# A change to a kernel

A Trainium2 kernel in raw Bass. Each change is traced through the code before it is run; then its result is given, and at the end why.

## The inputs

From the reference program:

~~~python
kernel_name = 'mk_decoder_preln_d1_seqx_r8_a5c6de'
~~~

The reference program's inputs, by name, type and shape:

~~~text
x: float32 [64, 64, 128]
ctx_1024: float32 [64, 64, 128]
L0_attn_Wq: float32 [128, 128]
L0_attn_bq: float32 [128]
L0_attn_Wk: float32 [128, 128]
L0_attn_bk: float32 [128]
L0_attn_Wv: float32 [128, 128]
L0_attn_bv: float32 [128]
L0_attn_Wo: float32 [128, 128]
L0_attn_bo: float32 [128]
L0_xattn_igate_kernel: float32 [384, 4]
L0_xattn_igate_bias: float32 [4]
L0_xattn_fgate_kernel: float32 [384, 4]
L0_xattn_fgate_bias: float32 [4]
L0_xattn_rms_scale: float32 [32]
L0_ffn_wqkv: float32 [2, 128, 1536]
L0_ffn_q_scale: float32 [2, 64]
L0_ffn_k_scale: float32 [2, 64]
L0_ffn_wo: float32 [2, 512, 128]
L0_ffn_ln_g: float32 [2, 128]
L0_ffn_ln_b: float32 [2, 128]
L0_ffn_w1: float32 [2, 128, 682]
L0_ffn_b1: float32 [2, 682]
L0_ffn_w2: float32 [2, 341, 128]
L0_ffn_b2: float32 [2, 128]
~~~

## The kernel

This version passes the check below. Parts that the changes do not touch are left out, as marked.

~~~python
from contextlib import ExitStack
import numpy as np
import concourse.bass as bass
from concourse import mybir
F32 = mybir.dt.float32
F32R = mybir.dt.float32r
BF16 = mybir.dt.bfloat16
ALU = mybir.AluOpType
ACT = mybir.ActivationFunctionType
X_AXIS = mybir.AxisListType.X
P = 128
NSEQ, SEQ, D = 64, 64, 128
# ... lines 13 to 16 left out
GN = GT * P
GS = GN // SEQ
AH, AHD, WIN = 16, 8, 5
HALF = WIN // 2
PADSEQ = SEQ + 2 * HALF
MH, MHD = 4, 32
LH, LHD = 8, 64
INNER = LH * LHD
# ... lines 25 to 39 left out
def wait(eng, sem, n):
    if ahead(n):
        eng.wait_ge(sem, n)
def live(i, lag, n):
    return not isinstance(i, int) or 0 <= i - lag < n
# ... lines 45 to 64 left out
def apart(eng, sem):
    eng.sem_inc(sem, 1)
class Norm:
    def __init__(self, sb, sem, tag):
# ... lines 69 to 76 left out
        self.s_apart = sem(f"{tag}_apart")
def norm_stats(dve, nm, x, g):
# ... lines 79 to 81 left out
    apart(dve, nm.s_apart)
# ... lines 83 to 94 left out
def load_phase(nc, t, dram):
    with ExitStack() as ctx:
# ... lines 97 to 109 left out
        def _(act):
            n = 0
            for name in ("wq", "wk", "wv", "wo", "abias", "bo", "gate_q", "gate_k", "gate_v", "gate_bias",
# ... lines 113 to 129 left out
        def _(dve):
# ... lines 131 to 138 left out
            dve.tensor_tensor(t["gate_kv"][:], t["gate_k"][:], t["gate_v"][:], ALU.add).then_inc(s_kv, 1)
            dve.tensor_scalar(t["rms1"][:], t["rms"][:], 1.0, None, ALU.add).then_inc(s_kv, 1)
def window_attention(nc, t):
    with ExitStack() as ctx:
# ... lines 143 to 151 left out
        h = sb("a_h", [P, GT, D])
# ... lines 153 to 166 left out
        ps_qkv = ps("a_ps_qkv", [P, 3, GN])
        ps_score = ps("a_ps_score", [P, 512])
        ps_spread = ps("a_ps_spread", [P, 2, GN])
        ps_out = ps("a_ps_out", [P, GT, D])
# ... lines 171 to 175 left out
        s_pturned, s_pT = sem("a_probs_turned"), sem("a_pT_ready")
        s_spread, s_pv, s_acc = sem("a_probs_spread"), sem("a_pv_ready"), sem("a_sum_of_pv")
        s_out, s_res, s_bias = sem("a_out_done"), sem("a_residual_done"), sem("a_bias_added")
        eps = c("eps")[:, 0:1]
        maskb = c("winmask").unsqueeze(1).broadcast_to([P, GT, WIN * AH])
        N = GROUPS
# ... lines 182 to 184 left out
        def _(pe):
            def step(i, _):
                if live(i, 2, N):
# ... lines 188 to 191 left out
                    for j in range(GT):
                        for w in range(WIN):
                            at = (j * WIN + w) * AH
                            mm = pe.matmul(ps_score[:, at:at + AH], prod[:, w, j * P:(j + 1) * P], c("headsum"),
                                           start=True, stop=True)
                    mm.then_inc(s_sc, 1)
                if live(i, 3, N):
                    g = i - 3
                    pe.wait_ge(s_acc, 4 * (g + 1))
                    wait(pe, s_res, g)
                    for j in range(GT):
                        mm = pe.matmul(ps_out[:, j, :], attnT[:, j * P:(j + 1) * P], t["wo"][:, :],
                                       start=True, stop=True)
                    mm.then_inc(s_out, 1)
                if live(i, 1, N):
                    g = i - 1
                    pe.wait_ge(s_h, GT * (g + 1))
                    wait(pe, s_pT, g - 1)
                    for j in range(GT):
                        mm = pe.transpose(ps_turn[:, j * P:(j + 1) * P], h[:, j, :], c("ident"))
                    mm.then_inc(s_turned, 1)
                    pe.wait_ge(s_hT, g + 1)
                    wait(pe, s_v, g)
                    for n, w in enumerate(("wq", "wk", "wv")):
                        pe.matmul(ps_qkv[:, n, :], t[w][:, :], hT[:, :], start=True, stop=True).then_inc(s_qkv, 1)
                if live(i, 2, N):
# ... lines 218 to 221 left out
                    for j in range(GT):
                        mm = pe.transpose(ps_turn[0:WIN * AH, j * P:(j + 1) * P],
                                          pnorm[:, j, :, :].rearrange("p w h -> p (w h)"), c("ident"))
                    mm.then_inc(s_pturned, 1)
                    pe.wait_ge(s_pT, g + 1)
# ... lines 227 to 232 left out
        def _(act):
            act.preload_act_table_set("natural_log_exp_and_others")
            def step(i, _):
# ... lines 236 to 239 left out
                if live(i, 1, N):
# ... lines 241 to 246 left out
                    act.activation(q[:], ps_qkv[:, 0, :].rearrange("p (s t) -> p s t", t=SEQ), ACT.Identity,
                                   bias=t["abias"][:, 0:1]).then_inc(s_q, 1)
                    act.wait_ge(s_qkv, 3 * g + 2)
                    act.activation(kpad[:, :, HALF:HALF + SEQ],
                                   ps_qkv[:, 1, :].rearrange("p (s t) -> p s t", t=SEQ), ACT.Identity,
                                   bias=t["abias"][:, 1:2]).then_inc(s_k, 1)
                    act.wait_ge(s_qkv, 3 * g + 3)
                    act.activation(vpad[:, bass.ds(g * GS, GS), HALF:HALF + SEQ],
                                   ps_qkv[:, 2, :].rearrange("p (s t) -> p s t", t=SEQ), ACT.Identity,
                                   bias=t["abias"][:, 2:3]).then_inc(s_v, 1)
                if live(i, 2, N):
                    g = i - 2
                    act.wait_ge(s_pturned, g + 1)
                    act.activation(pT[:], ps_turn[0:WIN * AH, :], ACT.Copy).then_inc(s_pT, 1)
# ... lines 261 to 267 left out
        def _(dve):
            def step(i, _):
                if live(i, 2, N):
# ... lines 271 to 274 left out
                    dve.tensor_tensor(flat, ps_score[:, 0:GT * WIN * AH].rearrange("p (j x) -> p j x", j=GT), maskb,
                                      ALU.add).then_inc(s_masked, 1)
# ... lines 277 to 282 left out
                if live(i, 3, N):
# ... lines 284 to 286 left out
                    dve.tensor_tensor(group_rows(X, g), ps_out[:], group_rows(X, g), ALU.add).then_inc(s_res, 1)
                if live(i, 2, N):
                    g = i - 2
                    dve.wait_ge(s_exp, g + 1)
                    dve.tensor_reduce(ssum[:], prob[:].rearrange("p j w h -> p j h w"), X_AXIS,
                                      ALU.add).then_inc(s_sum, 1)
# ... lines 293 to 321 left out
        def _(pool):
            def step(i, _):
                if live(i, 1, N):
# ... lines 325 to 331 left out
                    pool.tensor_tensor(group_rows(X, g), group_rows(X, g),
                                       t["bo"][:].unsqueeze(1).broadcast_to([P, GT, D]), ALU.add).then_inc(s_bias, 1)
                if live(i, 2, N):
# ... lines 335 to 337 left out
                    for w in range(1, WIN):
# ... lines 339 to 341 left out
                        pool.tensor_tensor(sums[w - 1], pv[:, 0, :] if w == 1 else sums[w - 2], pv[:, w, :],
                                           ALU.add).then_inc(s_acc, 1)
            sweep(pool, N, LAG, 1, step)
def mlstm(nc, t, dram):
    with ExitStack() as ctx:
# ... lines 347 to 352 left out
        X, Y, c = t["X"], t["Y"], t["c"]
# ... lines 354 to 356 left out
        h = sb("b_h", [P, GT, D])
        ctx_in = sb("b_ctx", [P, 2, GT, D])
# ... lines 359 to 392 left out
        s_norm, s_neps, s_inv, s_ho, s_hsq, s_ms, s_lms, s_rms, s_hn, s_hr, s_x, s_y = (
            sem(f"b_{n}") for n in ("norm", "norm_eps", "inverse", "ho", "ho_squared", "meansquare", "log_ms",
                                    "rms", "hn_ready", "hr_ready", "x_updated", "y_ready"))
        s_apart, s_apart_pool = sem("b_apart"), sem("b_apart_pool")
        N, LAG = GROUPS, 3
# ... lines 398 to 410 left out
        def _(pe):
            def step(i, par):
                if live(i, 2, N):
# ... lines 414 to 416 left out
                    for b in range(2):
                        pe.matmul(ps_decay[:, b, :], c("sameseq"), spread[:, b * 8:(b + 1) * 8, :],
                                  start=True, stop=False)
                        mm = pe.matmul(ps_decay[:, b, :], t["ident16"][:], t["keyquery16"][:],
                                       start=False, stop=True)
                    mm.then_inc(s_mbc, 1)
                if live(i, 1, N):
# ... lines 424 to 430 left out
                    for j in range(GT):
                        mm = pe.transpose(ps_turn[:, 1, j * P:(j + 1) * P], ctx_in[:, 1 - par, j, :], c("ident"))
                    mm.then_inc(s_turned, 1)
                if live(i, 2, N):
                    g = i - 2
                    wait(pe, s_weight, 2 * g)
                    for j in range(GT):
                        for s in range(2):
                            mm = pe.matmul(ps_score[s * SEQ:(s + 1) * SEQ, j // 2, (j % 2) * 256:(j % 2) * 256 + 256],
                                           cT[:, par, j * P + s * SEQ:j * P + (s + 1) * SEQ],
                                           qdiag[:, par, 2 * j + s, :, :], start=True, stop=True)
                        if j % 2:
                            mm.then_inc(s_st, 1)
                if live(i, 1, N):
# ... lines 445 to 448 left out
                    for j in range(GT):
# ... lines 450 to 452 left out
                        mm = pe.matmul(ps_small[:, at:at + 2 * MH], cT[:, 1 - par, j * P:(j + 1) * P],
                                       t["gate_kv"][:], start=False, stop=True)
                    mm.then_inc(s_gate, 1)
                def output(tiles):
                    for j in tiles:
                        for hd in range(MH):
                            for s in range(2):
                                at = (j % 2) * MH * (MHD + 1) + hd * (MHD + 1)
                                mm = pe.matmul(ps_decay[s * SEQ:(s + 1) * SEQ, j // 2, at:at + MHD + 1],
                                               weight[s * SEQ:(s + 1) * SEQ, j * MH + hd, :],
                                               ctxpad[s * SEQ:(s + 1) * SEQ, par, j, hd, :], start=True, stop=True)
                    mm.then_inc(s_av, 1)
                if live(i, 2, N):
# ... lines 466 to 468 left out
                    apart(pe, s_apart)
# ... lines 470 to 476 left out
                if live(i, 1, N):
# ... lines 478 to 482 left out
                    apart(pe, s_apart)
# ... lines 484 to 536 left out
        def _(dve):
            def step(i, par):
                if live(i, 2, N):
# ... lines 540 to 542 left out
                    for b in range(2):
                        dve.tensor_tensor(decay_log[:, b * 8:(b + 1) * 8, :],
                                          ps_decay[:, b, :].rearrange("p (x t) -> p x t", t=SEQ),
                                          u[:, par, b * 8:(b + 1) * 8].unsqueeze(2).broadcast_to([P, 8, SEQ]),
                                          ALU.add).then_inc(s_dlog, 1)
# ... lines 548 to 560 left out
                if live(i, 1, N):
# ... lines 562 to 564 left out
                    dve.tensor_tensor(gate[:], ps_small[:, G0:G0 + GT * 2 * MH].rearrange("p (j x) -> p j x", j=GT),
                                      t["gate_bias"][:].unsqueeze(1).broadcast_to([P, GT, 2 * MH]),
                                      ALU.add).then_inc(s_gsb, 1)
# ... lines 568 to 581 left out
                    dve.tensor_tensor_scan(umaxT[:], c("seqstart")[0:GH, :], ps_small[0:GH, U0:U0 + P], 0.0,
                                           ALU.add, ALU.max).then_inc(s_scan, 1)
# ... lines 584 to 590 left out
                if live(i, 2, N):
# ... lines 592 to 598 left out
                    dve.tensor_scalar(norm_eps[:], norm[:], 1e-6, None, ALU.add).then_inc(s_neps, 1)
# ... lines 600 to 606 left out
                                          [P, 2, 8, MHD]), ALU.mult).then_inc(s_ho, 1)
                if live(i, 0, N):
                    wait(dve, s_turned, i)
                    norm_apply(dve, nm, lambda j: h[:, j, :], X, i, s_h)
                if live(i, 2, N):
                    g = i - 2
                    dve.wait_ge(s_hsq, g + 1)
                    wait(dve, s_lms, g)
                    dve.tensor_reduce(ms[:], hsq[:], X_AXIS, ALU.add).then_inc(s_ms, 1)
                if live(i, 3, N):
                    g = i - 3
                    dve.wait_ge(s_x, g + 1)
                    wait(dve, s_y, GT * g)
                    norm_stats(dve, ny, X, g)
                if live(i, 2, N):
                    g = i - 2
                    dve.wait_ge(s_rms, g + 1)
                    wait(dve, s_hr, g)
                    dve.tensor_tensor(hn[:], ho[:], rms[:].unsqueeze(2).broadcast_to([P, GH, MHD]),
                                      ALU.mult).then_inc(s_hn, 1)
                if live(i, 3, N):
                    g = i - 3
                    norm_apply(dve, ny, lambda j: Y[:, g * GT + j, :], X, g, s_y)
            sweep(dve, N, LAG, 2, step)
        @block.gpsimd
        def _(pool):
            def step(i, par):
                if live(i, 1, N):
                    g = i - 1
                    pool.wait_ge(s_ctx[1 - par], ctx_count(g, 1 - par))
                    wait(pool, s_av, 2 * (g - 1))
                    apart(pool, s_apart_pool)
                    pool.tensor_scalar(ctxpad[:, 1 - par, :, :, 0:MHD],
                                       ctx_in[:, 1 - par, :, :].rearrange("p j (h d) -> p j h d", d=MHD),
                                       1.0, None, ALU.mult).then_inc(s_pad, 1)
                    pool.wait_ge(s_umax, g + 1)
                    wait(pool, s_mbc, g)
                    pool.tensor_tensor(spread[:], c("negfold").unsqueeze(1).broadcast_to([P, GH, SEQ]),
                                       umax[:].unsqueeze(2).broadcast_to([P, GH, SEQ]), ALU.mult).then_inc(s_spread, 1)
                if live(i, 2, N):
                    g = i - 2
                    pool.wait_ge(s_hn, g + 1)
                    wait(pool, s_x, g)
                    pool.tensor_tensor(hr[:], hn[:], t["rms1"][:].unsqueeze(1).broadcast_to([P, GH, MHD]),
                                       ALU.mult).then_inc(s_hr, 1)
                    pool.wait_ge(s_hr, g + 1)
                    pool.tensor_tensor(group_rows(X, g), group_rows(X, g),
                                       hr[:].rearrange("p (j h) d -> p j (h d)", j=GT), ALU.add).then_inc(s_x, 1)
            sweep(pool, N, LAG, 2, step)
def causal_attention(nc, t, layer):
    with ExitStack() as ctx:
        def sb(name, shape, dt=F32):
            return ctx.enter_context(nc.sbuf_tensor(f"c{layer}_{name}", shape, dt))
        def ps(name, shape):
            return ctx.enter_context(nc.psum_tensor(f"c{layer}_{name}", shape, F32))
        phase_sems = Semaphores(nc)
        ctx.callback(phase_sems.clear)
        def sem(name):
            return phase_sems(f"c{layer}_{name}")
        Y, c = t["Y"], t["c"]
        wqkv, wo, qks = t["wqkv"][layer], t["lwo"][layer], t["qks"][layer]
        HT = LHD // 2
        w_hi, w_lo = sb("w_hi", [P, 3 * INNER], F32R), sb("w_lo", [P, 3 * INNER], F32R)
        costab, sintab = sb("costab", [P, 2, LHD]), sb("sintab", [P, 2, LHD])
        xin = sb("xin", [P, D])
        xT = sb("xT", [P, P])
        x_hi, x_lo = sb("x_hi", [P, P], F32R), sb("x_lo", [P, P], F32R)
        qk = sb("qk", [P, 2 * LH, LHD])
        sq = sb("sq", [P, 2 * LH, LHD])
        rcos, rsin = sb("rcos", [P, 2 * LH, LHD]), sb("rsin", [P, 2 * LH, LHD])
        rsum, rot = sb("rsum", [P, 2 * LH, LHD]), sb("rot", [P, 2 * LH, LHD])
        ss, ssc, lss, inv = (sb(n, [P, 2 * LH]) for n in ("ss", "ssc", "lss", "inv"))
        v = sb("v", [P, 4, INNER])
        qkT = sb("qkT", [P, 2 * LH // 2, P])
        smax, ssum, sinv = (sb(n, [P, LH]) for n in ("smax", "ssum", "sinv"))
        score, prob, pnorm = (sb(n, [P, LH, SEQ]) for n in ("score", "prob", "pnorm"))
        pT = sb("pT", [P, INNER])
        oT = sb("oT", [P, LH // 2, P])
        ps_qkv = ps("ps_qkv", [P, 3, INNER])
        ps_qkT = ps("ps_qkT", [P, 2, 512])
# ... lines 687 to 693 stand in the diff
        s_qkv, s_qk, s_v, s_sq, s_rcos, s_rsin = (sem(n) for n in ("qkv_done", "qk_ready", "v_ready", "sq_ready",
                                                                   "rcos_ready", "rsin_ready"))
        s_ss, s_ssc, s_lss, s_inv, s_rsum, s_rot = (sem(n) for n in ("ss_ready", "ss_clipped", "log_ss", "inv_ready",
                                                                     "rsum_ready", "rot_ready"))
        s_rturned, s_qkT, s_sc, s_max, s_sub, s_exp = (sem(n) for n in ("rot_turned", "qkT_ready", "scores_done",
                                                                        "max_ready", "shifted", "exp_ready"))
        s_sum, s_sinv, s_pn, s_pturned, s_pT, s_av, s_oT, s_y, s_res = (
            sem(n) for n in ("sum_ready", "sum_inverse", "probs_ready", "probs_turned", "pT_ready", "output_done",
                             "oT_ready", "y_done", "residual_done"))
        s_apart = sem("apart")
        N, LAG = TILES, 4
        block = ctx.enter_context(nc.Block())
        @block.tensor
        def _(pe):
            pe.wait_ge(s_whi, 1)
            pe.wait_ge(s_wlo, 1)
            def step(i, par):
                if live(i, 1, N):
# ... lines 712 to 720 stand in the diff
                        pe.matmul(ps_qkv[:, n, :], x_lo[:], w_hi[:, cols], start=False,
                                  stop=True).then_inc(s_qkv, 1)
                if live(i, 0, N):
# ... lines 724 to 735 stand in the diff
                    wait(pe, s_qkT, 2 * g)
                    for x in range(LH):
                        mm = pe.transpose(ps_qkT[:, x // 4, (x % 4) * P:(x % 4 + 1) * P],
                                          rot[:, 2 * x:2 * x + 2, :].rearrange("p s k -> p (s k)"), c("ident"))
                        if x % 4 == 3:
                            mm.then_inc(s_rturned, 1)
                if live(i, 3, N):
                    g = i - 3
                    pe.wait_ge(s_pn, g + 1)
                    pe.wait_ge(s_v, g + 3 if live(i, 1, N) else N)
                    for x in range(LH // 2):
                        mm = pe.transpose(ps_qkv[:, 2, x * P:(x + 1) * P],
                                          pnorm[:, 2 * x:2 * x + 2, :].rearrange("p s k -> p (s k)"), c("ident"))
                    mm.then_inc(s_pturned, 1)
# ... lines 750 to 759 stand in the diff
                                mm = pe.matmul(ps_score[e * SEQ:(e + 1) * SEQ, x * P + s * SEQ:x * P + (s + 1) * SEQ],
                                               qkT[e * LHD:(e + 1) * LHD, x, s * SEQ:(s + 1) * SEQ],
# ... lines 762 to 773 stand in the diff
                            for e in range(2):
                                mm = pe.matmul(bank[e * LHD:(e + 1) * LHD, x * SEQ:(x + 1) * SEQ],
                                               v[s * SEQ:(s + 1) * SEQ, (par - 3) % 4,
                                                 (2 * x + e) * LHD:(2 * x + e + 1) * LHD],
                                               pT[s * SEQ:(s + 1) * SEQ, x * P + e * SEQ:x * P + (e + 1) * SEQ],
                                               start=True, stop=True)
                    mm.then_inc(s_av, 1)
            sweep(pe, N, LAG, 4, step)
        @block.scalar
        def _(act):
            act.preload_act_table_set("natural_log_exp_and_others")
            act.wait_ge(s_zero, 1)
            def step(i, par):
                if live(i, 1, N):
                    g = i - 1
                    wait(act, s_rcos, g)
                    wait(act, s_rsin, 2 * g)
                    for n in range(2):
                        act.wait_ge(s_qkv, 3 * g + n + 1)
                        act.activation(qk[:, n * LH:(n + 1) * LH, :].rearrange("p h d -> p (h d)"), ps_qkv[:, n, :],
                                       ACT.Copy).then_inc(s_qk, 1)
                if live(i, 0, N):
                    act.wait_ge(s_xturned, i + 1)
                    wait(act, s_xlo, i)
                    act.activation(xT[0:D // 2, :], ps_xT[0:D // 2, :], ACT.Copy).then_inc(s_xT, 1)
                    act.activation(xT[D // 2:D, :].rearrange("p (s t) -> p s t", t=SEQ)[:, :, 1:SEQ],
                                   ps_xT[D // 2:D, :].rearrange("p (s t) -> p s t", t=SEQ)[:, :, 0:SEQ - 1],
                                   ACT.Copy).then_inc(s_xT, 1)
                if live(i, 1, N):
                    g = i - 1
                    act.wait_ge(s_qkv, 3 * (g + 1))
                    wait(act, s_av, g - 3)
                    act.activation(v[:, (par - 1) % 4, :], ps_qkv[:, 2, :], ACT.Copy).then_inc(s_v, 1)
                if live(i, 2, N):
                    g = i - 2
                    wait(act, s_sc, g)
                    for n in range(2):
                        act.wait_ge(s_rturned, 2 * g + n + 1)
                        act.activation(qkT[:, 4 * n:4 * n + 4, :].rearrange("p x t -> p (x t)"), ps_qkT[:, n, :],
                                       ACT.Copy).then_inc(s_qkT, 1)
                if live(i, 1, N):
                    g = i - 1
                    act.wait_ge(s_qk, 2 * (g + 1))
                    wait(act, s_ss, g)
                    act.activation(sq[:], qk[:], ACT.Square).then_inc(s_sq, 1)
                if live(i, 3, N):
                    g = i - 3
                    act.wait_ge(s_pturned, g + 1)
                    wait(act, s_av, g)
                    act.activation(pT[:], ps_qkv[:, 2, :], ACT.Copy).then_inc(s_pT, 1)
                if live(i, 1, N):
                    g = i - 1
                    act.wait_ge(s_ssc, g + 1)
                    act.activation(lss[:], ssc[:], ACT.Ln).then_inc(s_lss, 1)
                    act.wait_ge(s_lss, g + 1)
                    wait(act, s_rot, g)
                    act.activation(inv[:], lss[:], ACT.Exp, scale=-0.5).then_inc(s_inv, 1)
                if live(i, 3, N):
                    g = i - 3
                    act.wait_ge(s_av, g + 1)
                    wait(act, s_y, g)
                    for s, bank in ((0, ps_o0), (1, ps_o1)):
                        act.activation(oT[:, :, s * SEQ:(s + 1) * SEQ],
                                       bank[:, 0:LH // 2 * SEQ].rearrange("p (x t) -> p x t", t=SEQ),
                                       ACT.Copy).then_inc(s_oT, 1)
                if live(i, 2, N):
                    g = i - 2
                    act.wait_ge(s_sub, g + 1)
                    wait(act, s_pn, g)
                    act.activation(prob[:], score[:], ACT.Exp, scale=8.0).then_inc(s_exp, 1)
            sweep(act, N, LAG, 4, step)
        @block.vector
        def _(dve):
            cos, sin = c("rot")[:, 0:2 * LHD], c("rot")[:, 2 * LHD:4 * LHD]
            two = lambda a: a.rearrange("p (n d) -> p n d", d=LHD)
            dve.wait_ge(t["s_layers"], t["layers_loaded"])
            dve.tensor_tensor(costab[:], two(cos), qks[:], ALU.mult).then_inc(s_tab, 1)
            dve.tensor_tensor(sintab[:, :, 0:HT], two(sin)[:, :, 0:HT], qks[:, :, HT:LHD], ALU.mult).then_inc(s_tab, 1)
            dve.tensor_tensor(sintab[:, :, HT:LHD], two(sin)[:, :, HT:LHD], qks[:, :, 0:HT],
                              ALU.mult).then_inc(s_tab, 1)
            dve.memset(xT[:], 0.0).then_inc(s_zero, 1)
            dve.tensor_copy(w_hi[:], wqkv[:]).then_inc(s_whi, 1)
            dve.wait_ge(s_whi, 1)
            dve.tensor_tensor(w_lo[:], wqkv[:], w_hi[:].bitcast(F32), ALU.subtract).then_inc(s_wlo, 1)
            dve.wait_ge(s_tab, 3)
            def step(i, par):
                if live(i, 0, N):
                    wait(dve, s_xturned, i)
                    dve.tensor_copy(xin[:], Y[:, i, :]).then_inc(s_xin, 1)
                if live(i, 3, N):
                    g = i - 3
                    dve.wait_ge(s_exp, g + 1)
                    dve.tensor_reduce(ssum[:], prob[:], X_AXIS, ALU.add).then_inc(s_sum, 1)
                    dve.wait_ge(s_sum, g + 1)
                    wait(dve, s_pn, g)
                    dve.reciprocal(sinv[:], ssum[:]).then_inc(s_sinv, 1)
                if live(i, 1, N):
                    g = i - 1
                    dve.wait_ge(s_qk, 2 * (g + 1))
                    wait(dve, s_rsum, g)
                    heads = lambda a: a.rearrange("p (n h) d -> p n h d", n=2)
                    tab = lambda a: a.unsqueeze(2).broadcast_to([P, 2, LH, a.shape[-1]])
                    dve.tensor_tensor(heads(rcos[:]), heads(qk[:]), tab(costab[:]), ALU.mult).then_inc(s_rcos, 1)
# ... lines 877 to 886 stand in the diff
                    dve.tensor_copy(x_hi[:], xT[:]).then_inc(s_xhi, 1)
                    dve.wait_ge(s_xhi, i + 1)
                    dve.tensor_tensor(x_lo[:], xT[:], x_hi[:].bitcast(F32), ALU.subtract).then_inc(s_xlo, 1)
                if live(i, 1, N):
                    g = i - 1
                    dve.wait_ge(s_sq, g + 1)
                    dve.tensor_reduce(ss[:], sq[:], X_AXIS, ALU.add).then_inc(s_ss, 1)
                    dve.wait_ge(s_ss, g + 1)
                    wait(dve, s_lss, g)
                    dve.tensor_scalar(ssc[:], ss[:], 1e-24, None, ALU.max).then_inc(s_ssc, 1)
                if live(i, 2, N):
                    g = i - 2
                    dve.wait_ge(s_sc, g + 1)
                    flat = ps_score[:].rearrange("p (h k) -> p h k", k=SEQ)
                    dve.tensor_reduce(smax[:], flat, X_AXIS, ALU.max).then_inc(s_max, 1)
                    dve.wait_ge(s_max, g + 1)
# ... lines 903 to 908 stand in the diff
            def step(i, par):
                if live(i, 3, N):
                    g = i - 3
                    pool.wait_ge(s_sinv, g + 1)
                    wait(pool, s_pturned, g)
                    pool.tensor_tensor(pnorm[:], prob[:], sinv[:].unsqueeze(2).broadcast_to([P, LH, SEQ]),
                                       ALU.mult).then_inc(s_pn, 1)
                if live(i, 1, N):
                    g = i - 1
                    pool.wait_ge(s_rcos, g + 1)
                    pool.wait_ge(s_rsin, 2 * (g + 1))
                    wait(pool, s_rot, g)
                    pool.tensor_tensor(rsum[:], rcos[:], rsin[:], ALU.add).then_inc(s_rsum, 1)
                    pool.wait_ge(s_rsum, g + 1)
                    pool.wait_ge(s_inv, g + 1)
                    wait(pool, s_rturned, 2 * g)
                    pool.tensor_tensor(rot[:], rsum[:], inv[:].unsqueeze(2).broadcast_to([P, 2 * LH, LHD]),
                                       ALU.mult).then_inc(s_rot, 1)
            sweep(pool, N, LAG, 4, step)
def gated_ffn(nc, t, dram, layer):
    last = layer == DEPTH - 1
    with ExitStack() as ctx:
        def sb(name, shape, dt=F32):
            return ctx.enter_context(nc.sbuf_tensor(f"f{layer}_{name}", shape, dt))
        def ps(name, shape):
            return ctx.enter_context(nc.psum_tensor(f"f{layer}_{name}", shape, F32))
        phase_sems = Semaphores(nc)
        ctx.callback(phase_sems.clear)
        def sem(name):
            return phase_sems(f"f{layer}_{name}")
        X, Y, c = t["X"], t["Y"], t["c"]
        w1, w2, cols, b2 = t["w1"][layer], t["w2"][layer], t["ffncols"][layer], t["b2"][layer]
        H2 = D // 2
        nm = Norm(sb, sem, "n")
        w_hi, w_lo = sb("w_hi", [P, 2 * HID], F32R), sb("w_lo", [P, 2 * HID], F32R)
        h = sb("h", [P, GT, D])
        hT = sb("hT", [P, GN])
        h_hi, h_lo = sb("h_hi", [P, GN], F32R), sb("h_lo", [P, GN], F32R)
        gelu = sb("gelu", [P, 2, GN])
        act_in = sb("gated", [P, 3, GN])
        ps_shift = ps("ps_shift", [P, 512])
        ps_turn = ps("ps_turn", [P, GN])
        ps_a = ps("ps_a", [P, 2, GN])
        ps_g = ps("ps_g", [P, 2, GN])
        ps_out = ps("ps_out", [P, GT, D])
        s_whi, s_wlo = sem("w_hi_ready"), sem("w_lo_ready")
        s_shift, s_h, s_turned, s_hT, s_hhi, s_hlo = (sem(n) for n in ("shifted", "h_ready", "h_turned", "hT_ready",
                                                                       "h_hi_ready", "h_lo_ready"))
        s_a, s_g, s_gelu, s_gated, s_out, s_bias, s_bias2, s_res = (
            sem(n) for n in ("a_done", "g_done", "gelu_ready", "gated_ready", "out_done", "bias_added", "x_added",
                             "residual_done"))
        s_store = sem("stored")
        N, LAG = GROUPS, 2
        NCH = len(HCH)
        block = ctx.enter_context(nc.Block())
        if last:
            @block.sync
            def _(sp):
                def step(i, _):
                    if live(i, 2, N):
                        g = i - 2
                        sp.wait_ge(s_res, g + 1)
                        dst = dram["out"].rearrange("(t p) f -> p t f", p=P)
                        sp.dma_start(dst[:, bass.ds(g * GT, GT), :], group_rows(Y, g)).then_inc(s_store, 16)
                sweep(sp, N, LAG, 1, step)
                sp.wait_ge(s_store, 16 * N)
        @block.tensor
        def _(pe):
            pe.wait_ge(s_whi, 1)
            pe.wait_ge(s_wlo, 1)
            def step(i, _):
                if live(i, 1, N):
                    g = i - 1
                    pe.wait_ge(s_h, 2 * GT * (g + 1))
                    wait(pe, s_hT, g)
                    for j in range(GT):
                        mm = pe.transpose(ps_turn[:, j * P:(j + 1) * P], h[:, j, :], c("ident"))
                    mm.then_inc(s_turned, 1)
                if live(i, 2, N):
                    g = i - 2
                    pe.wait_ge(s_gated, NCH * (g + 1))
                    wait(pe, s_res, g)
                    for j in range(GT):
                        for n, m in enumerate(HCH):
                            mm = pe.matmul(ps_out[:, j, :], act_in[0:m, n, j * P:(j + 1) * P], w2[0:m, n, :],
                                           start=(n == 0), stop=(n == NCH - 1))
                    mm.then_inc(s_out, 1)
# ... lines 996 to 1006 left out
                if live(i, 0, N):
                    wait(pe, s_h, 2 * GT * i)
                    pe.matmul(ps_shift[:, 0:GT * H2], c("shift"), Y[:, bass.ds(i * GT, GT), H2:D],
# ... lines 1010 to 1030 left out
        def _(dve):
# ... lines 1032 to 1034 left out
            def step(i, _):
# ... lines 1036 to 1042 left out
                if live(i, 2, N):
# ... lines 1044 to 1046 left out
                    dve.tensor_tensor(group_rows(Y, g), ps_out[:], group_rows(Y, g), ALU.add).then_inc(s_res, 1)
                if live(i, 1, N):
                    g = i - 1
                    wait(dve, s_out, g)
                    for n, m in enumerate(HCH):
                        dve.wait_ge(s_a, NCH * g + n + 1)
                        dve.wait_ge(s_gelu, NCH * g + n + 1)
                        dve.scalar_tensor_tensor(out=act_in[0:m, n, :], in0=ps_a[0:m, n % 2, :],
                                                 scalar=cols[0:m, n:n + 1], in1=gelu[0:m, n % 2, :],
                                                 op0=ALU.add, op1=ALU.mult).then_inc(s_gated, 1)
                if live(i, 0, N):
                    wait(dve, s_h, 2 * GT * i)
                    dve.wait_ge(s_shift, i + 1)
                    for j in range(GT):
                        dve.bn_stats(nm.stats[:, j, 0:6], Y[:, i * GT + j, 0:H2]).then_inc(nm.s_stats, 1)
                        dve.bn_stats(nm.stats[:, j, 6:12], ps_shift[:, j * H2:(j + 1) * H2]).then_inc(nm.s_stats, 1)
                    dve.wait_ge(nm.s_stats, 2 * GT * (i + 1))
                    apart(dve, nm.s_apart)
# ... lines 1065 to 1068 left out
                    for j in range(GT):
                        for half, src in ((0, Y[:, i * GT + j, 0:H2]), (1, ps_shift[:, j * H2:(j + 1) * H2])):
# ... lines 1071 to 1074 left out
        def _(pool):
            def step(i, _):
                if live(i, 1, N):
                    g = i - 1
                    pool.wait_ge(s_h, 2 * GT * (g + 1))
                    pool.tensor_tensor(group_rows(Y, g), group_rows(Y, g),
                                       b2[:].unsqueeze(1).broadcast_to([P, GT, D]), ALU.add).then_inc(s_bias, 1)
                    if last:
                        pool.wait_ge(s_bias, g + 1)
                        pool.tensor_tensor(group_rows(Y, g), group_rows(Y, g), group_rows(X, g),
                                           ALU.add).then_inc(s_bias2, 1)
            sweep(pool, N, LAG, 1, step)
def build(nc, dram):
    with ExitStack() as ctx:
        def sb(name, shape, dt=F32):
            return ctx.enter_context(nc.sbuf_tensor(name, shape, dt))
        t = {"const": sb("const", [P, NCONST]), "X": sb("X", [P, TILES, D])}
        t["c"] = lambda name: t["const"][:, CONSTS[name][0]:CONSTS[name][1]]
        for name in ("wq", "wk", "wv", "wo"):
            t[name] = sb(name, [P, D])
        t["abias"] = sb("abias", [P, 3])
        t["bo"] = sb("bo", [P, D])
# ... lines 1097 to 1107 left out
        t["Y"] = sb("Y", [P, TILES, D])
        t["rms1"] = sb("rms1", [P, MHD])
        for name, shape in (("wqkv", [P, 3 * INNER]), ("lwo", [P, LH // 2, D]), ("qks", [P, 2, LHD]),
                            ("w1", [P, 2 * HID]), ("w2", [P, len(HCH), D]), ("ffncols", [P, 8]), ("b2", [P, D])):
# ... lines 1112 to 1152 left out
def kernel(**inputs):
# ... lines 1154 to 1160 left out
    ins = {
        "x": arr("x").reshape(TOKENS, D), "ctx": arr("ctx_1024").reshape(TOKENS, D), "const": const,
        "winspread": spread,
        "wq": arr("L0_attn_Wq").T, "wk": arr("L0_attn_Wk").T, "wv": arr("L0_attn_Wv").T, "wo": arr("L0_attn_Wo").T,
# ... lines 1165 to 1168 left out
    ins["gate_q"], ins["gate_k"], ins["gate_v"] = gates[:D], gates[D:2 * D], gates[2 * D:]
# ... lines 1170 to 1172 left out
    for layer in range(DEPTH):
# ... lines 1174 to 1181 left out
        ins[f"lwo{layer}"] = arr("L0_ffn_wo")[layer].reshape(LH // 2, P, D).transpose(1, 0, 2)
# ... lines 1183 to 1185 left out
        ins[f"w2{layer}"] = np.concatenate([w2, np.zeros((len(HCH) * P - HID, D), np.float32)]).reshape(
            len(HCH), P, D).transpose(1, 0, 2)
# ... lines 1188 to 1195 left out
    dram["out"] = nc.dram_tensor("out", [TOKENS, D], F32, kind="ExternalOutput").ap()
    build(nc, dram)
    r = run_bass_kernel_spmd(nc, [arrays], core_ids=[0])
    return np.asarray(r.results[0]["out"]).reshape(NSEQ, SEQ, D)
~~~

## The check

Each version is built for the chip and then run in the instruction-level simulator with its race detector on. The run must end, and the outputs must be finite and agree with the reference within bounds. A version can fail by a data race, a semaphore race, a deadlock, NaN or inf, wrong values, a read of memory that it has not written, or a refusal by the build. The simulator fills memory that was never written with NaN and refuses most reads of bytes that still belong to an earlier tile.

## Change 1, to the kernel above

~~~diff
--- before.py
+++ after.py
@@ -687,7 +687,7 @@
         ps_score = ps("ps_score", [P, 512])
         ps_o0 = ps("ps_o0", [P, 512])
         ps_o1 = ps("ps_o1", [P, 512])
-        ps_y, ps_xT = ps_o0[:, 384:512], ps_o1[:, 384:512]
+        ps_y, ps_xT = ps_qkv[:, 2, 0:D], ps_o1[:, 384:512]
         s_tab, s_whi, s_wlo, s_zero = sem("tables_ready"), sem("w_hi_ready"), sem("w_lo_ready"), sem("xT_zeroed")
         s_xin, s_xturned, s_xT, s_xhi, s_xlo = (sem(n) for n in ("xin_ready", "x_turned", "xT_ready", "x_hi_ready",
                                                                  "x_lo_ready"))
@@ -712,9 +712,12 @@
                     g = i - 1
                     pe.wait_ge(s_xlo, g + 1)
                     for n in range(3):
-                        wait(pe, s_qk if n < 2 else s_pT, 2 * (g - 1) + n + 1 if n < 2 else g - 2)
-                        if n == 2:
+                        if n < 2:
+                            wait(pe, s_qk, 2 * (g - 1) + n + 1)
+                        else:
                             wait(pe, s_v, g)
+                            wait(pe, s_pT, g - 2)
+                            wait(pe, s_res, g - 3)
                         cols = slice(n * INNER, (n + 1) * INNER)
                         pe.matmul(ps_qkv[:, n, :], x_hi[:], w_hi[:, cols], start=True, stop=False)
                         pe.matmul(ps_qkv[:, n, :], x_hi[:], w_lo[:, cols], start=False, stop=False)
@@ -724,12 +727,6 @@
                     pe.wait_ge(s_xin, i + 1)
                     wait(pe, s_oT, 2 * min(i - 3, N) if isinstance(i, int) else 2 * (i - 3))
                     pe.transpose(ps_xT, xin[:], c("ident")).then_inc(s_xturned, 1)
-                if live(i, 4, N):
-                    g = i - 4
-                    pe.wait_ge(s_oT, 2 * (g + 1))
-                    for x in range(LH // 2):
-                        mm = pe.matmul(ps_y, oT[:, x, :], wo[:, x, :], start=(x == 0), stop=(x == LH // 2 - 1))
-                    mm.then_inc(s_y, 1)
                 if live(i, 2, N):
                     g = i - 2
                     pe.wait_ge(s_rot, g + 1)
@@ -750,10 +747,9 @@
                 if live(i, 2, N):
                     g = i - 2
                     wait(pe, s_sub, g)
+                    pe.wait_ge(s_qkT, 2 * (g + 1))
                     pe.matmul(ps_score[:], t["ident16"][:], t["causal16"][:], start=True, stop=False,
                               skip_group_check=True)
-                    pe.wait_ge(s_qkT, 2 * (g + 1))
-                    apart(pe, s_apart)
                     for x in range(LH // 2):
                         for s in range(2):
                             for e in range(2):
@@ -762,12 +758,18 @@
                                                qkT[e * LHD:(e + 1) * LHD, LH // 2 + x, s * SEQ:(s + 1) * SEQ],
                                                start=False, stop=True, skip_group_check=True)
                     mm.then_inc(s_sc, 1)
+                if live(i, 4, N):
+                    g = i - 4
+                    pe.wait_ge(s_oT, 2 * (g + 1))
+                    pe.wait_ge(s_pT, g + 2 if live(i, 3, N) else N)
+                    for x in range(LH // 2):
+                        mm = pe.matmul(ps_y, oT[:, x, :], wo[:, x, :], start=(x == 0), stop=(x == LH // 2 - 1))
+                    mm.then_inc(s_y, 1)
                 if live(i, 3, N):
                     g = i - 3
                     pe.wait_ge(s_pT, g + 1)
                     if live(i, 0, N):
                         pe.wait_ge(s_xT, 2 * (i + 1))
-                    wait(pe, s_res, g)
                     apart(pe, s_apart)
                     for x in range(LH // 2):
                         for s, bank in ((0, ps_o0), (1, ps_o1)):
@@ -877,10 +879,6 @@
                     for lo, hi in ((0, HT), (HT, 0)):
                         dve.tensor_tensor(heads(rsin[:])[:, :, :, lo:lo + HT], heads(qk[:])[:, :, :, hi:hi + HT],
                                           tab(sintab[:, :, lo:lo + HT]), ALU.mult).then_inc(s_rsin, 1)
-                if live(i, 4, N):
-                    g = i - 4
-                    dve.wait_ge(s_y, g + 1)
-                    dve.tensor_tensor(Y[:, g, :], ps_y, Y[:, g, :], ALU.add).then_inc(s_res, 1)
                 if live(i, 0, N):
                     dve.wait_ge(s_xT, 2 * (i + 1))
                     wait(dve, s_qkv, 3 * i)
@@ -903,6 +901,10 @@
                     wait(dve, s_exp, g)
                     dve.tensor_tensor(score[:], flat, smax[:].unsqueeze(2).broadcast_to([P, LH, SEQ]),
                                       ALU.subtract).then_inc(s_sub, 1)
+                if live(i, 4, N):
+                    g = i - 4
+                    dve.wait_ge(s_y, g + 1)
+                    dve.tensor_tensor(Y[:, g, :], ps_y, Y[:, g, :], ALU.add).then_inc(s_res, 1)
             sweep(dve, N, LAG, 4, step)
         @block.gpsimd
         def _(pool):
~~~

### Trace

1. Hunks in order.
- `ps_y` moves from `ps_o0[:, 384:512]` to `ps_qkv[:, 2, 0:D]`, the bank shared by the v projection and the turned probabilities.
- The third qkv matmul waits on `s_v >= g`, `s_pT >= g-2` and now `s_res >= g-3`.
- The PE output-projection block leaves its place after the x transpose.
- `s_qkT` is waited for before the causal matmul, and `apart` there goes.
- The projection block returns after the scores with an added wait on `s_pT`. The av block loses `wait(pe, s_res, g)`.
- The DVE residual add moves from mid-step to the end of the step.

2. New operand legality. `ps_y` is [128, 128] fp32, 512 bytes at the start of one 2 KiB bank. The four K=128 matmuls open with `start=(x == 0)`. DVE reads one PSUM input and Y from SBUF. Legal, and no space is added.

3. Bank 2 users on PE at step i: v projection of tile i-1, pnorm transposes of tile i-3, y of tile i-4. Readers: ACT `v`, ACT `pT`, DVE residual add.

4. First trips. At i=1 to 3 the v projection has no y before it. At i=3 the transpose for tile 0 waits `s_v >= 3`, so v of tile 2 has been read. At i=4, y of tile 0 waits `s_oT >= 2` and `s_pT >= g+2 = 2`, which covers pT of tile 1, the occupant just written. At i=5 the v projection of tile 4 waits `s_res >= 1`, which is the add of tile 0. These counts are exact.

5. Middle trip i=10. v projection of tile 9: `s_v >= 9`, `s_pT >= 7` (tile 6, turned at i=9), `s_res >= 6` (tile 5, y at i=9). Transpose of tile 7: `s_v >= 10`. y of tile 6: `s_pT >= 8`, tile 7. Each reader is closed before the next writer.

6. Can the middle trip block? DVE ends step 10 waiting `s_y >= 7`. PE needs `s_pT >= 8`; ACT reaches pT after v, qkT and sq, which need earlier PE work and `s_ss` of the previous step. Pnorm needs `s_sinv`, produced at the start of the DVE step. The scores need `s_sub` of the previous tile. The v projection needs an add from step 9. No cycle appears.

7. Does removing `s_res` from av hurt `ps_o0`? y no longer lives there. The earlier ACT reads are covered by y's own `pe.wait_ge(s_oT, 2 * (g + 1))`, which is 2*(i-3), earlier in the same step; at i=3 there are none. `ps_xT` in `ps_o1` is still read before av by the `s_xT` wait. Clean.

8. Score hunk: the causal matmul and the score matmuls run in PE program order, and the Trainium skill's TensorE page says matmuls complete in that order. `apart` only increments a semaphore nobody is shown waiting for. `s_qkT` comes from earlier PE work in this step, so moving it up cannot block.

9. Drain: the only PE wait on `s_res` now sits under `live(i, 1, N)`, whose last trip is i=N. What guards bank 2 afterwards?
- i=N: y of tile N-4, read by the add that makes `s_res` N-3.
- i=N+1: the transpose of tile N-2 waits `s_pn >= N-1`, fed by `s_sinv` from a DVE reciprocal queued behind that add. This is protection through DVE queue order only.
- i=N+2: the same shape for tile N-1, then y of tile N-2, after which `s_y` is N-1.
- i=N+3: `live(i, 3, N)` is false, so no transpose and no `s_pn` wait. y of tile N-1 waits only `s_oT >= 2N` and `s_pT >= N`.

10. Do those two waits imply that DVE has finished adding tile N-2? `s_pT = N` was already met before y at N+2. `s_oT = 2N` comes from ACT after `s_av >= N` and `wait(act, s_y, g)` with g=N-1. `s_av` comes from PE after y at N+2. The chain is PE, ACT, PE; it never passes through DVE. The add of tile N-2 starts from `s_y >= N-1` and reports only on `s_res`, which no PE instruction then awaits.

11. So y of tile N-1, a start=True write to `ps_qkv[:, 2, 0:D]`, is unordered with the DVE read of tile N-2 from the same bytes. In the old code `wait(pe, s_res, g)` in av at N+2 demanded N-1 and closed exactly this pair. The body of `sweep` is left out, but tile N-1 needs trip N+3 for its residual.

12. Weighing: the steady state holds and no deadlock is found. The tail has a write-after-read on one PSUM bank that no semaphore orders, whatever the timing, and a race detector should report it. Actual timing probably lets the add finish first, so wrong values are less likely than a race report. The forecast is a data race at the last projection.

Verdict before the run: it fails with a data race (chance of passing: 7 in 100).

### Result

The version failed with a data race.

~~~text
PsumBankConflict: PSUM bank conflict (core 0): PE WRITE(c0_ps_qkv) and the earlier DVE READ(c0_ps_qkv) both use PSUM bank 2, partitions 0-31, and nothing orders them: the earlier instruction is DVE instruction #970 and engine PE is only synchronized with DVE instructions through #969.
Prior Instruction I-4612 : DVE TensorTensor wait:S[c0_y_done]>=31 out=[dt.float32@Y_set+3840:[[4096, 128], [1, 128]]] in=[dt.float32@c0_ps_qkv_set+1024:[[1536, 128], [1, 128]], dt.float32@Y_set+3840:[[4096, 128], [1, 128]]] op=AluOpType.add  update:S[c0_residual_done]++1
Current Instruction I-3665 :  PE Matmult wait:S[c0_pT_ready]>=32 out=[dt.float32@c0_ps_qkv_set+1024:[[1536, 128], [1, 128]]] in=[dt.float32@lwo0_set:[[512, 128], [1, 128]], dt.float32@c0_oT_set:[[512, 128], [1, 128]]] start_tensor_calc=True stop_tensor_calc=False tile_size=(128, 128) tile_position=(0, 0) 
~~~

## Trying a fix

Steps 9 to 11 found this. With N=32, DVE #970 (y_done>=31) is the add of tile 30; the PE Matmult (pT_ready>=32) opens y of tile 31 at trip 35. PE knows DVE only through #969. The projection block itself can await `s_res`, since the v projection has ended.

~~~diff
--- before.py
+++ after.py
@@ -763,4 +763,5 @@
                     pe.wait_ge(s_oT, 2 * (g + 1))
                     pe.wait_ge(s_pT, g + 2 if live(i, 3, N) else N)
+                    wait(pe, s_res, g)
                     for x in range(LH // 2):
                         mm = pe.matmul(ps_y, oT[:, x, :], wo[:, x, :], start=(x == 0), stop=(x == LH // 2 - 1))
~~~

For tile 31 the new wait demands `s_res >= 31`, exactly the add of tile 30. In trips with a v projection that matmul already demands `s_res >= i - 4`, the same count, so nothing new can block there. In the drain the awaited add belongs to the previous trip and needs only the previous projection. The last projection is the final write to bank 2 in this phase, so a hidden second fault is unlikely. Chance of passing: 94 in 100.

The patched version passed the check.

The run confirms that the wait closes the reported pair and blocks nothing; the patched version was not run on a chip. It cures the fault and gives up no part of the change. The forecast's "needs only the previous projection" is false: DVE also queues the add behind the reciprocal, which waits for `s_exp`, though all of that rests on earlier PE work. The transposes at trips 33 and 34 still rest on DVE queue order.

## Why change 1 failed

The deciding rule, from the message and the Trainium skill's PSUM page: two engines on one bank and quadrant must be ordered. Before the change, `wait(pe, s_res, g)` before av supplied that order for `ps_y` at i = 34.

On a chip nothing orders them either; an overlap would raise `PSUM_COLLISION` and spoil the read. Whether they overlap in time is not run.

The trace in hindsight. The forecast was right, and steps 9 and 11 decided it.

Step 10 is false in "it never passes through DVE": av of tile 31 waits `s_pT` >= 32, which descends from the transposes, `s_pn`, `s_sinv` and the DVE reciprocal. That link ends before the add, as "through #969" fits, so the finding stands.

The counts of step 5 hold, `s_res` >= 6 and `s_pT` >= 7 at i = 10, and so does `s_y` = N-1 at i = N+2 in step 9. Step 11 rested on `sweep`, left out, reaching trip N+3; the message bears that out. Step 9's queue-order protection at i = N+1 and N+2 is unchanged in the patched version, which passed.

To carry over. When a PSUM result moves into a bank shared with other writers and its reader's wait moves under a different `live` guard, run the drain trips and check that each later write is still ordered after the last reader once that guard has ended, by a wait of its own or through a chain of waits and queue order.
